# A change to a kernel

A Trainium2 kernel in raw Bass for eight cores. Each change is traced through the code before it is run; then its result is given, and at the end why.

## The inputs

From the reference program:

~~~python
kernel_name = 'mk_xattn_ffn_d2_seqx_r4_0f377d'
~~~

The reference program's inputs, by name, type and shape, before any split over the cores:

~~~text
x: float32 [2, 512, 1024]
ctx_4096: float32 [2, 1024, 1024]
mask_1x1xSxS2_ff0: float32 [1, 1, 512, 1024]
L0_xattn_x1_scale: float32 [1]
L0_xattn_x1_zp: float32 [1]
L0_xattn_x2_scale: float32 [1]
L0_xattn_x2_zp: float32 [1]
L0_ffn_W_base: float32 [1024, 1024]
L0_ffn_b_base: float32 [1024]
L0_ffn_W_router: float32 [8, 1024]
L0_ffn_lora_A: float32 [8, 16, 1024]
L0_ffn_lora_B: float32 [8, 1024, 16]
L1_xattn_q_proj_w: float32 [4096, 1024]
L1_xattn_k_proj_w: float32 [1024, 1024]
L1_xattn_v_proj_w: float32 [1024, 1024]
L1_xattn_o_proj_w: float32 [1024, 4096]
L1_xattn_q_norm_w: float32 [128]
L1_xattn_k_norm_w: float32 [128]
L1_ffn_A_w: float32 [512, 1024]
L1_ffn_B_w: float32 [1024, 512]
L1_ffn_Wq_w: float32 [16, 1024]
L1_ffn_keys: float32 [64, 16]
~~~

## The kernel

This version passes the check below. Parts that the changes do not touch are left out, as marked.

~~~python
from contextlib import ExitStack
import concourse.bass as bass
from concourse import mybir
F32 = mybir.dt.float32
F16 = mybir.dt.float16
I32 = mybir.dt.int32
BF16 = mybir.dt.bfloat16
ALU = mybir.AluOpType
ACT = mybir.ActivationFunctionType
NCORES = 8
P = 128
B = 2
S = 512
D = 1024
KV = 1024
KC = D // P
# ... lines 17 to 19 left out
HG = NH // NG
W512 = 512
NE, RANK = 8, 16
ER = NE * RANK
RA = NE + ER
NX, XR, RD = 64, 8, 16
BOT = NX * XR
BC = BOT // P
BLK = KC * W512
PIECES = 4
PIECE = BLK // PIECES
# ... lines 31 to 33 left out
WSC = 64.0
IWSC = 1.0 / WSC
# ... lines 36 to 39 left out
BIG = 3.0e38
SCALING_ONE = 2.0
SCALING_TWO = 2.0
PASSES = ((0, 0), (0, 1), (1, 0))
# ... lines 44 to 50 left out
UNIT_BANKS = 3
# ... lines 52 to 63 left out
FIRST, SPLITS = {}, []
for n, (name, _, _) in enumerate(ITEMS[:A_ITEM]):
    FIRST[name] = len(SPLITS)
# ... lines 67 to 80 left out
O_WITH = (2, 3, 5, 5, 6, 7, 8, 9, 10, 11, 11, 12, 13, 14, 15, 15)
FIRST_O = [name for name, _, _ in ITEMS].index("O0")
for g in range(NG):
    for c in range(PIECES):
        t = O_WITH[HG * g + c] if g < 4 else HG * g + c
# ... lines 86 to 91 stand in the diff
SPLIT_WITH[NH - 1] = (len(SPLITS) - 1,)
TILES = NH
AHEAD = 3
RING_E = 4
DIVIDED_BY_DVE = [t % HG == HG - 1 and t != 2 * HG - 1 for t in range(NH)]
# ... lines 97 to 105 left out
class Links:
    def __init__(self, eng, sem):
        self.eng, self.sem, self.n = eng, sem, 0
    def mark(self, ins):
        self.n += 1
        ins.then_inc(self.sem, 1)
    def wait(self):
        self.eng.wait_ge(self.sem, self.n)
    def __call__(self, ins):
        self.mark(ins)
        self.wait()
# ... lines 117 to 124 left out
def build(nc, x, ctx_kn, ctx_t, mask, quant, wblk, wra, lora_b, bias, normw, wqr, keys_t, out):
    with ExitStack() as mem:
        def sem(name):
            return mem.enter_context(nc.semaphore(name))
        def sb(name, shape, dt):
            return mem.enter_context(nc.sbuf_tensor(name, shape, dt))
# ... lines 131 to 154 left out
        wa_s = [k_mem[:, 2 * l * BLK:2 * l * BLK + KC * WIDE].rearrange("p (k n) -> p k n", k=KC) for l in range(2)]
# ... lines 156 to 163 left out
        maskt = sb("maskt", [P, KV], F32)
        ident = sb("ident", [P, P], F32)
        ident_b = sb("ident_b", [P, P], BF16)
        ones = sb("ones", [P, P], F16)
# ... lines 168 to 173 left out
        rs = sb("rs", [P, 2], F32)
        ss = sb("ss", [P, 2, 4, HG], F32)
        junk = sb("junk", [P, W512], BF16)
# ... lines 177 to 179 left out
        pick = sb("pick", [P, 8], F32)
        ex = sb("ex", [P, NE], F32)
        wts = sb("wts", [P, NE], F32)
        sc = sb("sc", [P, 4], F32)
        hg = sb("hg", [P, ER], F32)
# ... lines 185 to 191 stand in the diff
        w_mean = [sb(f"w_mean{l}", [P, HG], F16) for l in range(2)]
        sq_sum = sb("sq_sum", [P, 3], F32)
        rep2a, rep2b, ex2, gt = (c_mem[:, 4 * BOT + 2 * NX * i:4 * BOT + 2 * NX * (i + 1)].bitcast(F32)
                                      for i in range(4))
        zg = c_mem[:, 0:2 * BOT].bitcast(F32)
        zt = [c_mem[:, (2 + l) * BOT:(3 + l) * BOT].rearrange("p (k n) -> p k n", k=BC) for l in range(2)]
        psum = mem.enter_context(nc.psum_tensor("psum", [P, 8, W512], F32))
        bank = [psum[:, i, :] for i in range(8)]
        col_bank, prod_bank, low_bank = [bank[3], bank[4]], [bank[5], bank[6]], bank[7]
        c1_turned_bank = bank[5].bitcast(BF16).rearrange("p (k n) -> p k n", k=KT)
        turn_bank, share_bank = [bank[3], bank[4]], [bank[7], bank[2]]
        def value_bank(g, half=0):
            return bank[5 + half] if g == NG - 1 else bank[2]
        def score_bank(t):
            return 5 if t <= SINGLE or t % 2 == 0 else 0
        def normed_bank(m):
# ... lines 208 to 221 stand in the diff
        w_in = [sem(f"w_in{r}") for r in range(RING_W)]
        w_hi, w_lo = sem("w_hi"), sem("w_lo")
        half_in = {(kind, n, half): sem(f"{kind}_start{n}_{half}") for kind, n, half in FIRST_HALVES}
        start_hi, start_lo = sem("start_hi"), sem("start_lo")
        ct_in = [sem(f"ct_in{r}") for r in range(RING_T)]
        ct_hi, ct_lo = sem("ct_hi"), sem("ct_lo")
        cn_in = [sem(f"cn_in{r}") for r in range(RING_N)]
        c_lin, c_round, c2_done, c2_summed = sem("c_lin"), sem("c_round"), sem("c2_done"), sem("c2_summed")
        qc_done, v_links, gate = sem("qc_done"), sem("v_links"), sem("gate")
        unit_done, unit_used = sem("unit_done"), sem("unit_used")
        v_hi, sq_done = sem("v_hi"), sem("sq_done")
        turned, t_hi, t_lo = sem("turned"), sem("t_hi"), sem("t_lo")
        h_done = sem("h_done")
        x_lin, x_round, c1_done, c1_turned, c1_copied = (
            sem(n) for n in ("x_lin", "x_round", "c1_done", "c1_turned", "c1_copied"))
        prod_done = sem("prod_done")
        h_turned, h_hi, h_lo = sem("h_turned"), sem("h_hi"), sem("h_lo")
        low_done, exp_ask, exp_done = sem("low_done"), sem("exp_ask"), sem("exp_done")
        hg_done, hg_turned, hg_hi, hg_lo = sem("hg_done"), sem("hg_turned"), sem("hg_hi"), sem("hg_lo")
        half_done, base_done = sem("half_done"), sem("base_done")
        scored, masked, exped, recip = (sem(n) for n in ("scored", "masked", "exped", "recip"))
        normed = [sem("normed_act"), sem("normed_dve")]
# ... lines 244 to 252 stand in the diff
        def columns(q):
            return SMALL if q == FIRST["S"] else PIECE
        def staged(q):
            flat = stage[:, q % RING_W, 0:columns(q)]
            return flat.rearrange("p (k n) -> p k n", k=KC // PIECES) if SPLITS[q][0] == A_ITEM else flat
        def parts(q, l):
# ... lines 259 to 261 left out
            if item == A_ITEM:
                rows = KC // PIECES
                return wa_s[l][:, c * rows:(c + 1) * rows, NX:WIDE]
# ... lines 265 to 303 left out
        ADDED = [(g, 1) for g in range(NG - 2)] + [(NG - 2, 0), (NG - 2, 1)]
        def added(g, n):
            return ADDED.index((g, n)) + 1
        LAST_PIECES = ((0, slice(0, W512)), (1, slice(0, W512 // 2)), (1, slice(W512 // 2, W512)))
# ... lines 308 to 313 left out
        def y_piece(n, cols):
            return (bank[3] if cols.start else y_bank[n])[:, cols]
        with nc.Block() as block:
            @block.sync
            def _(sp):
                def load_w(q):
                    item, c = SPLITS[q]
                    name, blk, _ = ITEMS[item]
                    if q >= RING_W:
                        lo_wait(sp, q - RING_W)
# ... lines 324 to 327 left out
                    sp.dma_start(stage[:, q % RING_W, 0:columns(q)], src).then_inc(w_in[q % RING_W], 16)
                def load_ctx_t(t):
                    if t >= RING_T:
                        sp.wait_ge(ct_lo, t - RING_T + 1)
                    sp.dma_start(ct_f[t % RING_T], ctx_t[t, :, :]).then_inc(ct_in[t % RING_T], 16)
                def load_ctx(j):
                    if j >= RING_N:
                        sp.wait_ge(c2_done, j - RING_N + 1)
                    sp.dma_start(ctx_f[j % RING_N], ctx_kn[j, :, :]).then_inc(cn_in[j % RING_N], 16)
                for kind, n, half in FIRST_HALVES:
                    cols = start_columns(half)
                    if kind == "ct":
                        sp.dma_start(ct_f[n][:, cols], ctx_t[n, :, cols]).then_inc(half_in[kind, n, half], 16)
                    else:
                        first = n * PIECE + half * PIECE // 2
                        sp.dma_start(staged(n)[:, cols], wblk[ITEMS[0][1], :, first:first + PIECE // 2])\
                            .then_inc(half_in[kind, n, half], 16)
                load_ctx_t(RING_T)
                sp.dma_start(qp[:, :], quant).then_inc(const_in, 16)
                load_ctx_t(RING_T + 1)
                sp.dma_start(xa[:, :], x).then_inc(x_in, 16)
# ... lines 349 to 355 left out
                load_w(8)
                sp.dma_start(nw[:, :], normw).then_inc(norm_in, 16)
                load_ctx(6)
                load_w(9)
                load_ctx(7)
# ... lines 361 to 374 stand in the diff
                sp.wait_ge(out_sent, 16 * len(LAST_PIECES))
            @block.gpsimd
            def _(pool):
                nc.gpsimd.memset(ident[:, :], 0.0).then_inc(const_set, 1)
                nc.gpsimd.memset(ident_b[:, :], 0.0).then_inc(const_set, 1)
                nc.gpsimd.memset(ones[:, :], 1.0).then_inc(const_set, 1)
                nc.gpsimd.memset(off[:, :], -(RND + QMID)).then_inc(const_set, 1)
                pool.wait_ge(const_set, 4)
# ... lines 383 to 408 stand in the diff
                    item, c = SPLITS[q]
                    if c == 0:
                        slot_free(act, ITEMS[item][0])
                    if (item, c) == (A_ITEM, PIECES - 1):
                        act.wait_ge(scored, 5 * HG)
                    act.wait_ge(w_in[q % RING_W], 16 * loads_before(q, RING_W, STARTS))
                    if ITEMS[item][0] == "O7":
                        nc.scalar.activation(parts(q, 0), staged(q), ACT.Copy, scale=WSC,
                                             accum_out=w_sum[:, c:c + 1]).then_inc(w_hi, 1)
                    else:
                        nc.scalar.activation(parts(q, 0), staged(q), ACT.Copy, scale=WSC).then_inc(w_hi, 1)
                def ctx_high(t):
                    act.wait_ge(ct_in[t % RING_T], 16 * loads_before(t, RING_T, RING_T))
                    nc.scalar.activation(ctx_tile(0, t), ct_f[t % RING_T], ACT.Copy)\
# ... lines 423 to 429 left out
                def split_turned(n, banks):
                    for c in range(2):
                        act.wait_ge(h_turned, 2 * n + c + 1)
                        nc.scalar.activation(ht[0][:, 4 * c:4 * c + 4, :], banks[c].rearrange("p (k n) -> p k n", k=4),
                                             ACT.Copy).then_inc(h_hi, 1)
# ... lines 435 to 444 left out
                def unit(u):
# ... lines 446 to 456 left out
                    for j in range(HG):
                        ins = nc.scalar.activation(junk[:, j * P:(j + 1) * P], bank[u % UNIT_BANKS][:, j * P:(j + 1) * P],
                                                   ACT.Square, accum_out=ss[:, m % 2, 0, j:j + 1])
                    ins.then_inc(sq_done, 1)
                    if m and u < NU - LATE:
                        turned_high(m - 1)
                def between(u):
# ... lines 464 to 467 left out
                    if u == 2:
                        act.wait_ge(h_done, 1)
                        nc.scalar.activation(h[:, :], h[:, :], ACT.Relu, scale=qc[:, 0:1], bias=qp[:, 1:2])\
                            .then_inc(x_lin, 1)
                    if u == 3:
                        act.wait_ge(const_set, 6)
                        act.wait_ge(x_round, 1)
                        nc.scalar.activation(c1, h[:, :], ACT.Identity, bias=off[:, 0:1], accum_out=rs[:, 0:1])\
                            .then_inc(c1_done, 1)
                    if u == C1_TURN:
                        act.wait_ge(c1_turned, 1)
                        nc.scalar.activation(c1t, c1_turned_bank, ACT.Copy).then_inc(c1_copied, 1)
# ... lines 480 to 482 left out
                        act.wait_ge(exp_ask, 1)
                        nc.scalar.activation(ex[:, :], lg[:, 0:NE], ACT.Exp, bias=sc[:, 0:1]).then_inc(exp_done, 1)
                    if u == BASE1:
                        act.wait_ge(hg_turned, 1)
# ... lines 487 to 492 stand in the diff
                    nc.scalar.activation(prob[r], prob[r], ACT.Exp, bias=stat[:, 0, r:r + 1], scale=-1.0,
                                         accum_out=stat[:, 1, r:r + 1]).then_inc(exped, 1)
                def value_high(g, half=0):
                    act.wait_ge(o_done, g + half + 1)
# ... lines 497 to 499 left out
                    nc.scalar.activation(ot[g % 2][0][:, cols], value_bank(g, half)[:, cols], ACT.Copy).then_inc(o_hi, 1)
                def divide(t):
                    r = t % RING_E
                    act.wait_ge(recip, t + 1)
                    nc.scalar.activation(prob[r], prob[r], ACT.Copy, scale=stat[:, 2, r:r + 1]).then_inc(normed[0], 1)
                for kind, n, half in FIRST_HALVES:
                    cols = start_columns(half)
                    act.wait_ge(half_in[kind, n, half], 16)
                    if kind == "ct":
                        nc.scalar.activation(ctx_tile(0, n)[:, cols], ct_f[n][:, cols], ACT.Copy)\
# ... lines 510 to 524 left out
                for t in range(TILES):
# ... lines 526 to 534 left out
                    for c in range(2):
                        act.wait_ge(p_turned, 2 * t + c + 1)
                        nc.scalar.activation(pt[g % 2][0][:, 4 * c:4 * c + 4, i * P:(i + 1) * P],
                                             turn_bank[c].rearrange("p (k n) -> p k n", k=4), ACT.Copy).then_inc(p_hi, 1)
# ... lines 539 to 547 left out
                def square_sum(i):
# ... lines 549 to 552 left out
                    nc.scalar.activation(junk[:, cols], h_piece(i), ACT.Square, accum_out=sq_sum[:, i:i + 1])\
                        .then_inc(sq_summed, 1)
                def last_high(c):
                    act.wait_ge(h_turned, 5 + c)
                    nc.scalar.activation(ht[0][:, 4 * c:4 * c + 4, :], h4_bank[c].rearrange("p (k n) -> p k n", k=4),
                                         ACT.Copy).then_inc(h_hi, 1)
                square_sum(0)
                last_high(0)
                square_sum(1)
# ... lines 562 to 571 stand in the diff
                def low(q):
                    dve.wait_ge(w_hi, q + 1)
                    nc.vector.scalar_tensor_tensor(parts(q, 1), staged(q), WSC, parts(q, 0), ALU.mult, ALU.subtract)\
                        .then_inc(w_lo, 1)
                def ctx_low(t):
                    dve.wait_ge(ct_hi, t + 1)
                    nc.vector.tensor_tensor(ctx_tile(1, t), ct_f[t % RING_T],
                                            ctx_tile(0, t), ALU.subtract)\
                        .then_inc(ct_lo, 1)
                def ctx_round(j):
                    dve.wait_ge(c_lin, j + 1)
                    nc.vector.tensor_scalar(ctx_f[j % RING_N], ctx_f[j % RING_N], QMAX, RND, ALU.min, ALU.add)\
                        .then_inc(c_round, 1)
                def ctx_shift(j):
                    dve.wait_ge(c_round, j + 1)
                    nc.vector.tensor_scalar(c2[:, j, :], ctx_f[j % RING_N], RND + QMID, None, ALU.subtract)\
# ... lines 588 to 596 left out
                def whole_stats():
                    link.wait()
                    dve.sem_inc(gate, 1)
# ... lines 600 to 609 left out
                def split_turned(n, banks):
                    for c in range(2):
                        dve.wait_ge(h_hi, 2 * n + c + 1)
                        nc.vector.tensor_tensor(ht[1][:, 4 * c:4 * c + 4, :], banks[c].rearrange("p (k n) -> p k n", k=4),
                                                ht[0][:, 4 * c:4 * c + 4, :], ALU.subtract).then_inc(h_lo, 1)
                def turned_low(m):
# ... lines 616 to 618 left out
                    if kind == "K":
                        dst = [k[:, HG * b:HG * (b + 1), t * P:(t + 1) * P] for k in kt]
                        nc.vector.tensor_tensor(dst[1], src, dst[0], ALU.subtract).then_inc(t_lo, 1)
# ... lines 622 to 625 left out
                def unit(u):
                    kind, b, t = UNITS[u]
                    src = bank[u % UNIT_BANKS]
                    if kind == "V":
                        dve.wait_ge(v_hi, u + 1)
                        nc.vector.scalar_tensor_tensor(v[1][:, b, t, :], src, IWSC, v[0][:, b, t, :],
                                                       ALU.mult, ALU.subtract).then_inc(unit_used, 1)
# ... lines 633 to 646 left out
                def route():
                    dve.wait_ge(low_done, 1)
                    link(nc.vector.tensor_scalar(lg[:, 0:NE], low_bank[:, 0:NE], IWSC, None, ALU.mult))
                    dve.sem_inc(gate, 1)
# ... lines 651 to 653 left out
                    dve.sem_inc(gate, 1)
                    link(nc.vector.match_replace(rep[:, :], pick[:, :], lg[:, :], BIG))
                    dve.wait_ge(exp_done, 1)
                    link(nc.vector.scalar_tensor_tensor(wts[:, :], rep[:, 0:NE], BIG, ex[:, :], ALU.is_equal, ALU.mult,
                                                        accum_out=sc[:, 1:2]))
# ... lines 659 to 665 left out
                def between(u):
# ... lines 667 to 675 left out
                    if u == 2:
                        dve.wait_ge(x_lin, 1)
                        nc.vector.tensor_scalar(h[:, :], h[:, :], QMAX, RND, ALU.min, ALU.add).then_inc(x_round, 1)
# ... lines 679 to 687 left out
                    if u == PRODUCT:
# ... lines 689 to 697 left out
                        link.wait()
                        stats()
                    if u == PRODUCT + 1:
# ... lines 701 to 703 left out
                        link(nc.vector.tensor_tensor(xa[:, :], xa[:, :], biast, ALU.add))
# ... lines 705 to 708 left out
                    if u == BASE1:
                        dve.wait_ge(hg_hi, 1)
                        nc.vector.tensor_tensor(hgt[1][:, :], low_bank[:, 256:256 + ER], hgt[0][:, :], ALU.subtract)\
                            .then_inc(hg_lo, 1)
                    if u == LORA:
                        dve.wait_ge(base_done, 1)
                        for n in range(2):
                            link.mark(nc.vector.scalar_tensor_tensor(x_half(n), prod_bank[n], IWSC, x_half(n),
                                                                     ALU.mult, ALU.add))
                        link.wait()
                        stats()
# ... lines 720 to 725 stand in the diff
                for kind, n, half in FIRST_HALVES:
                    cols = start_columns(half)
                    firsts += not half
                    if not half:
                        dve.wait_ge(start_hi, firsts)
                    if kind == "ct":
                        if half:
                            dve.wait_ge(ct_hi, n + 1)
                        nc.vector.tensor_tensor(ctx_tile(1, n)[:, cols], ct_f[n][:, cols], ctx_tile(0, n)[:, cols],
                                                ALU.subtract).then_inc(ct_lo if half else start_lo, 1)
                    else:
                        if half:
                            dve.wait_ge(w_hi, n + 1)
                        nc.vector.scalar_tensor_tensor(parts(n, 1)[:, cols], staged(n)[:, cols], WSC, parts(n, 0)[:, cols],
                                                       ALU.mult, ALU.subtract).then_inc(w_lo if half else start_lo, 1)
# ... lines 741 to 743 left out
                link(nc.vector.tensor_scalar(qc[:, 2:3], qp[:, 1:2], -1.0, QMID, ALU.mult, ALU.add))
# ... lines 745 to 749 left out
                def add_mask(t):
# ... lines 751 to 754 left out
                    dve.sem_inc(gate, 1)
                    nc.vector.tensor_tensor_reduce(
                        out=prob[r].rearrange("p (n w) -> p n w", n=2), in0=psum[:, score_bank(t):score_bank(t) + 2, :],
                        in1=maskt[:, :].rearrange("p (n w) -> p n w", n=2), scale=-1.0, scalar=BIG,
                        op0=ALU.add, op1=ALU.min, accum_out=stat[:, 0, r:r + 1]).then_inc(masked, 1)
# ... lines 760 to 767 left out
                def value_low(g, half=0):
                    dve.wait_ge(o_hi, g + half + 1)
                    cols = value_columns(g, half)
                    nc.vector.tensor_tensor(ot[g % 2][1][:, cols], value_bank(g, half)[:, cols], ot[g % 2][0][:, cols],
                                            ALU.subtract).then_inc(o_lo, 1)
# ... lines 773 to 780 left out
                for u in range(NU - LATE):
                    unit(u)
                    between(u)
                    if u in SCORE_AFTER:
                        if SCORE_AFTER[u] == 0:
                            dve.wait_ge(mask_in, 16)
# ... lines 787 to 791 left out
                for t in range(TILES):
# ... lines 793 to 805 left out
                    for c in range(2):
                        part = [p[:, 4 * c:4 * c + 4, i * P:(i + 1) * P] for p in pt[g % 2]]
                        dve.wait_ge(p_hi, 2 * t + c + 1)
                        nc.vector.tensor_tensor(part[1], turn_bank[c].rearrange("p (k n) -> p k n", k=4), part[0],
                                                ALU.subtract).then_inc(p_lo, 1)
                    if t == TILES - 1:
                        value_low(NG - 1, 0)
                        dve.wait_ge(share_used, added(NG - 2, 0))
                        dve.sem_inc(gate, 1)
# ... lines 815 to 819 left out
                    for n, q in enumerate(SPLIT_WITH.get(t, ())):
# ... lines 821 to 826 left out
                nc.vector.scalar_tensor_tensor(w_mean[1][:, :], w_sum[:, :], 1.0 / D, w_mean[0][:, :],
                                               ALU.mult, ALU.subtract).then_inc(mean_lo, 1)
                share_add(NG - 2, 1)
                dve.wait_ge(share_used, added(NG - 2, 1))
                dve.sem_inc(gate, 1)
                half_stats(1)
                value_low(NG - 1, 1)
                whole_stats()
                first, first_w, first_eps, centre, gain = (st[:, i:i + 1] for i in (15, 16, 17, 18, 19))
                link(first_rsqrt(nc, st[:, 14:15], first))
# ... lines 837 to 843 stand in the diff
                    dve.wait_ge(share_done, 2 * (NG - 1) + i + 1)
                    n, cols = H_PIECES[i]
                    nc.vector.scalar_tensor_tensor(h_piece(i), last_share(n, cols), first_w, h_piece(i), ALU.mult, ALU.add)\
                        .then_inc(h_done, 1)
                def last_add(i):
                    n, cols = H_PIECES[i]
                    nc.vector.scalar_tensor_tensor(x_half(n)[:, cols], last_share(n, cols), IWSC, x_half(n)[:, cols],
                                                   ALU.mult, ALU.add).then_inc(last_used, 1)
                def last_low(c):
                    dve.wait_ge(h_hi, 5 + c)
                    nc.vector.tensor_tensor(ht[1][:, 4 * c:4 * c + 4, :], h4_bank[c].rearrange("p (k n) -> p k n", k=4),
                                            ht[0][:, 4 * c:4 * c + 4, :], ALU.subtract).then_inc(h_lo, 1)
                var, half_y, gain_w = st[:, 14:15], st[:, 13:14], st[:, 16:17]
                root = Links(dve, root_links)
# ... lines 858 to 870 left out
                def root_square():
                    root.mark(nc.vector.scalar_tensor_tensor(half_y, gain, -0.5, gain, ALU.mult, ALU.mult))
                def root_scale():
                    root.wait()
                    root.mark(nc.vector.tensor_tensor(half_y, half_y, var, ALU.mult))
                def root_step():
                    root.wait()
                    root.mark(nc.vector.scalar_tensor_tensor(gain, half_y, 1.5, gain, ALU.add, ALU.mult))
                def chain_wait():
                    link.wait()
                    dve.sem_inc(gate, 1)
# ... lines 882 to 884 left out
                root_step()
                root.wait()
                root_square()
                root_scale()
                root_step()
# ... lines 890 to 926 stand in the diff
                    dve.wait_ge(last_used, i + 1)
                    dve.wait_ge(y_done, i + 1)
                    nc.vector.scalar_tensor_tensor(x_half(n)[:, cols], y_piece(n, cols), sc2[:, 3:4], x_half(n)[:, cols],
                                                   ALU.mult, ALU.add).then_inc(y_added, 1)
            @block.tensor
            def _(pe):
                def product(dst, left, right, first=True, last=True):
                    n = len(left)
                    for k in range(n):
                        for l, r in PASSES:
                            ins = nc.tensor.matmul(dst, left[k][l], right[k][r], start=(first and k == 0 and (l, r) == PASSES[0]),
                                                   stop=(last and k == n - 1 and (l, r) == PASSES[-1]))
                    return ins
                def warm(dst, n):
                    for _ in range(n):
                        nc.tensor.matmul(dst, ones[:, :], ones[:, :].unsqueeze(1).broadcast_to([P, W512 // P, P]),
                                         start=True, stop=True)
                def turn_half(banks, c, done):
                    for j in range(4):
                        k = 4 * c + j
                        ins = nc.tensor.transpose(banks[c][:, j * P:(j + 1) * P], h[:, k * P:(k + 1) * P], ident[:, :])
                    ins.then_inc(done, 1)
# ... lines 949 to 953 left out
                def unit(u, chunks=range(KC)):
# ... lines 955 to 962 left out
                    if name == "Q0":
                        pe.wait_ge(h_lo, 4)
                    if u >= UNIT_BANKS:
                        pe.wait_ge(unit_used, u - UNIT_BANKS + 1)
                    for k in chunks:
                        if u == 0 and k < 2 * STARTS and k % 2 == 0:
                            pe.wait_ge(start_lo, first_half("w", k // 2))
                        elif (new and k % 2 == 0) or (u == 0 and k < 2 * STARTS):
                            lo_wait(pe, FIRST[name] + k // 2)
                        for l, r in PASSES:
                            left = ht[l][:, k, :] if kind == "Q" else ctx_s[l][:, t, k, :]
                            ins = nc.tensor.matmul(bank[u % UNIT_BANKS], left, w[r][:, k, :],
                                                   start=(k == 0 and (l, r) == PASSES[0]),
                                                   stop=(k == KC - 1 and (l, r) == PASSES[-1]))
                    if k == KC - 1:
                        ins.then_inc(unit_done, 1)
                def turn_unit(m):
# ... lines 980 to 982 left out
                    for j in range(HG):
                        ins = nc.tensor.transpose(normed_bank(m)[:, j * P:(j + 1) * P], kn[m % 2][:, j * P:(j + 1) * P],
                                                  ident[:, :])
                    ins.then_inc(turned, 1)
                def between(u):
                    wra_s, lb_s = small_views()
                    if u == C1_TURN:
                        pe.wait_ge(const_set, 6)
                        pe.wait_ge(c1_done, 1)
                        for k in range(KC):
                            ins = nc.tensor.transpose(c1_turned_bank[:, k, :], c1[:, k * P:(k + 1) * P], ident_b[:, :])
                        ins.then_inc(c1_turned, 1)
                    if u == PRODUCT:
# ... lines 996 to 998 left out
                        for n in range(2):
                            nc.tensor.matmul(col_bank[n], ones[:, :], c2_sum[:, n * W512:(n + 1) * W512], start=True, stop=True)
                            for k in range(KT):
                                ins = nc.tensor.matmul(prod_bank[n], c1t[:, k, :], c2[:, k, n * W512:(n + 1) * W512],
                                                       start=(k == 0), stop=(k == KT - 1))
                        ins.then_inc(prod_done, 1)
# ... lines 1005 to 1007 left out
                    if u == LOW:
                        pe.wait_ge(h_lo, 2)
                        lo_wait(pe, FIRST["S"])
                        product(low_bank[:, 0:RA], [[x[:, k, :] for x in ht] for k in range(KC)],
                                [[x[:, k, :] for x in wra_s] for k in range(KC)]).then_inc(low_done, 1)
                    for o, at in enumerate((LOW, BASE1)):
                        if u == at:
                            if o:
                                pe.wait_ge(hg_done, 1)
                                nc.tensor.transpose(low_bank[:, 256:256 + ER], hg[:, :], ident[:, :]).then_inc(hg_turned, 1)
                            w = blocks(f"B{o}", KC)
                            split_wait(pe, f"B{o}")
                            product(prod_bank[o], [[x[:, k, :] for x in ht] for k in range(KC)],
                                    [[x[:, k, :] for x in w] for k in range(KC)], last=False).then_inc(half_done, 1)
                    if u == LORA:
                        pe.wait_ge(hg_lo, 1)
                        lo_wait(pe, FIRST["S"] + 1)
                        for o in range(2):
                            ins = product(prod_bank[o], [[x[:, :] for x in hgt]],
                                          [[x[:, o * W512:(o + 1) * W512] for x in lb_s]], first=False)
                        ins.then_inc(base_done, 1)
# ... lines 1029 to 1040 stand in the diff
                        pe.wait_ge(t_lo, len(NORMED))
                    else:
                        pe.wait_ge(masked, t - 1)
                    for n in range(2):
                        for l, r in PASSES:
                            ins = nc.tensor.matmul(bank[score_bank(t) + n], qt[l][:, t, :],
                                                   kt[r][:, g, n * W512:(n + 1) * W512],
                                                   start=((l, r) == PASSES[0]), stop=((l, r) == PASSES[-1]))
                    ins.then_inc(scored, 1)
                def turn(t):
                    by_dve = DIVIDED_BY_DVE[t]
                    pe.wait_ge(normed[by_dve], DIVIDED_BY_DVE[:t + 1].count(by_dve))
                    for c in range(2):
# ... lines 1054 to 1057 left out
                        for j in range(4):
                            k = 4 * c + j
                            ins = nc.tensor.transpose(turn_bank[c][:, j * P:(j + 1) * P], prob[t % RING_E][:, k * P:(k + 1) * P],
                                                      ident[:, :])
                        ins.then_inc(p_turned, 1)
                def weigh(g, quarter):
# ... lines 1064 to 1069 left out
                    for k in (2 * quarter, 2 * quarter + 1):
                        for l, r in PASSES:
                            ins = nc.tensor.matmul(value_bank(g), v[l][:, g // HG, k, g % HG * P:(g % HG + 1) * P],
                                                   pt[g % 2][r][:, k, :], start=(k == 0 and (l, r) == PASSES[0]),
                                                   stop=(k == KT - 1 and (l, r) == PASSES[-1]))
                    if quarter == 3:
                        ins.then_inc(o_done, 1)
                def weigh_half(half):
# ... lines 1078 to 1080 left out
                    for k in range(KT):
                        for l, r in PASSES:
                            ins = nc.tensor.matmul(value_bank(g, half)[:, cols], v[l][:, g // HG, k, g % HG * P:(g % HG + 1) * P],
                                                   pt[g % 2][r][:, k, cols], start=(k == 0 and (l, r) == PASSES[0]),
                                                   stop=(k == KT - 1 and (l, r) == PASSES[-1]))
                    ins.then_inc(o_done, 1)
                def share(g, n):
# ... lines 1088 to 1092 left out
                    if g == 0 and n == 0:
                        for i in heads:
                            lo_wait(pe, SPLITS.index((FIRST_O, i)))
                            ins = product(share_bank[n], [[x[:, i * P:(i + 1) * P] for x in ot[g % 2]]],
                                          [[x[:, i, 0:W512] for x in w]], first=i == 0, last=False)
                        ins.then_inc(share_done, 1)
                        return
                    split_wait(pe, f"O{g}")
                    ins = product(share_bank[n], [[x[:, i * P:(i + 1) * P] for x in ot[g % 2]] for i in heads],
                                  [[x[:, i, n * W512:(n + 1) * W512] for x in w] for i in heads],
                                  first=g == 0 or (g - 1, n) in ADDED, last=(g, n) in ADDED)
                    ins.then_inc(share_done, 1)
# ... lines 1105 to 1141 left out
                def last_piece(i):
                    n, cols = H_PIECES[i]
                    product(last_share(n, cols), *last_parts(range(HG), n, cols)).then_inc(share_done, 1)
                def last_turn(c, chunks):
                    for k in chunks:
                        ins = nc.tensor.transpose(h4_bank[c][:, k % 4 * P:(k % 4 + 1) * P], h[:, k * P:(k + 1) * P], ident[:, :])
                    if k % 4 == 3:
                        ins.then_inc(h_turned, 1)
# ... lines 1150 to 1156 left out
                product(mean_bank, [[x[:, i * P:(i + 1) * P] for x in ot[(NG - 1) % 2]] for i in range(HG)],
                        [[x[:, i:i + 1] for x in w_mean] for i in range(HG)]).then_inc(mean_done, 1)
                product(share_bank[0], *last_parts(range(HG // 2, HG), 0, whole), first=False).then_inc(share_done, 1)
# ... lines 1160 to 1166 left out
                wb = blocks("B", BC)
                def z_pass(half, l, r, chunks=range(KC)):
                    first = half * (NX + BOT // 2)
                    dst = z_half[1] if half else z_bank[0][:, 0:NX + BOT // 2]
                    for k in chunks:
                        ins = nc.tensor.matmul(dst, ht[l][:, k, :], wa_s[r][:, k, first:(WIDE if half else NX + BOT // 2)],
# ... lines 1173 to 1179 stand in the diff
                pe.wait_ge(h_done, 6)
                last_turn(1, range(6, 8))
                z_pass(0, 0, 1, halves[0])
                pe.wait_ge(h_lo, 5)
                z_pass(0, 1, 0, halves[0])
                pe.wait_ge(h_hi, 6)
                z_pass(0, 0, 0, halves[1])
# ... lines 1187 to 1215 stand in the diff
           L1_ffn_A_w, L1_ffn_B_w, L1_ffn_Wq_w, L1_ffn_keys):
    import numpy as np
    import concourse.bacc as bacc
    from concourse.bass_utils import run_bass_kernel_spmd
    def blocks(w):
        return np.asarray(w).reshape(-1, W512, KC, P).transpose(0, 3, 2, 1).reshape(-1, P, BLK)
# ... lines 1222 to 1229 left out
    shared = {
        "quant": np.broadcast_to(np.concatenate(scalars, axis=1), (P, 4)),
        "wblk": wblk,
        "wra": ra.reshape(RA, KC, P).transpose(2, 1, 0).reshape(P, SMALL),
# ... lines 1234 to 1250 left out
    ins = [nc.dram_tensor(n, a.shape, mybir.dt.from_np(a.dtype), kind="ExternalInput").ap()
# ... lines 1252 to 1256 left out
~~~

## The check

Each version is built for the chip and then run in the instruction-level simulator with its race detector on. The run must end, and the outputs must be finite and agree with the reference within bounds. A version can fail by a data race, a semaphore race, a deadlock, NaN or inf, wrong values, a read of memory that it has not written, or a refusal by the build. The simulator fills memory that was never written with NaN and refuses most reads of bytes that still belong to an earlier tile. The race detector takes semaphore waits and drains, with what follows from them, as order. Queue order serves between TensorE's matmuls and transposes, except in the row-tile case below; on another engine it does not order a compute instruction's write after an earlier compute instruction's read, whatever the distance. It also counts as data races, when nothing orders them, two engines on one PSUM bank and 32-partition quadrant, reads included; two matmuls from different row tiles of one tiling mode into one bank and quadrant; and two Pool instructions in which different Q7 cores both read or both write the same 16 partitions, the cores being counted from each operand's start partition. A wait on an engine's compute instruction covers its earlier compute instructions. Most reads of SBUF or PSUM bytes last written under another tensor's name are refused, padding included.

## Change 1, to the kernel above

~~~diff
--- before.py
+++ after.py
@@ -86,6 +86,7 @@
         SPLIT_WITH[t] = SPLIT_WITH.get(t, ()) + (SPLITS.index((FIRST_O + g, c)),)
         if t in BESIDE_O:
             SPLIT_WITH[t] += (SPLITS.index(BESIDE_O[t]),)
+MIX_WITH = 27
 WIDE = NX + W512
 FIRST_O_END = SPLITS.index((FIRST_O, PIECES - 1))
 SPLIT_WITH[NH - 2] += SPLIT_WITH[NH - 1]
@@ -185,7 +186,7 @@
         hgt = [sb(f"hgt{l}", [P, ER], F16) for l in range(2)]
         stat = sb("stat", [P, 3, RING_E], F32)
         wq = sb("wq", [P, KC * RD], F32)
-        mix = sb("mix", [P, KC * NX], F32)
+        m_s = [sb(f"m_s{l}", [P, KC * NX], F16) for l in range(2)]
         m16 = sb("m16", [P, 2, 8], F32)
         sc2 = sb("sc2", [P, 4], F32)
         w_sum = sb("w_sum", [P, HG], F32)
@@ -208,14 +209,20 @@
             if m >= len(NORMED) - 2:
                 return bank[len(NORMED) - 1 - m]
             return bank[7] if m >= ONE_TURN else bank[3 + m % 2]
-        h4_bank, z_bank, zt_bank, y_bank = [bank[0], bank[1]], [bank[3], bank[4]], bank[5], [bank[0], bank[1]]
+        h4_bank, z_bank, y_bank = [bank[0], bank[1]], [bank[3], bank[4]], [bank[0], bank[1]]
+        GATED = (range(0, 1), range(1, 2), range(2, BC))
+        zt_bank = [bank[5], bank[6], bank[7]]
         z_half = [z_bank[0][:, NX:NX + BOT // 2], z_bank[1][:, BOT // 2:BOT]]
-        sco = z_bank[0][:, 0:NX]
+        mix_bank, sco = bank[6], z_bank[0][:, 0:NX]
         mean_bank = bank[4][:, 0:1]
-        def zt_half(l, half):
-            return zt[l][:, half * BC // 2:(half + 1) * BC // 2, :]
-        def zt_turned(half):
-            return zt_bank.rearrange("p (k n) -> p k n", k=BC)[:, half * BC // 2:(half + 1) * BC // 2, :]
+        def zt_part(l, i):
+            return zt[l][:, GATED[i].start:GATED[i].stop, :]
+        def zt_turned(i):
+            return zt_bank[i][:, 0:len(GATED[i]) * P].rearrange("p (k n) -> p k n", n=P)
+        def z_part(i):
+            first = z_half[GATED[i].start * 2 // BC]
+            start = GATED[i].start % (BC // 2) * P
+            return first[:, start:start + len(GATED[i]) * P]
         norm_in = sem("norm_in")
         const_in, const_set, x_in, bias_in, mask_in, router_in = (
             sem(n) for n in ("const_in", "const_set", "x_in", "bias_in", "mask_in", "router_in"))
@@ -244,9 +251,10 @@
         p_turned, p_hi, p_lo = sem("p_turned"), sem("p_hi"), sem("p_lo")
         o_done, o_hi, o_lo = sem("o_done"), sem("o_hi"), sem("o_lo")
         share_done, share_used, last_used = sem("share_done"), sem("share_used"), sem("last_used")
-        mix_scaled, mix_made, mix_summed, mix_split = (
-            sem(n) for n in ("mix_scaled", "mix_made", "mix_summed", "mix_split"))
-        exp2_ask, exp2_done, z_done, zg_done = sem("exp2_ask"), sem("exp2_done"), sem("z_done"), sem("zg_done")
+        wq_turned, wq_copied, mix_clear, mix_done, mix_hi, mix_lo, mix_moved = (
+            sem(n) for n in ("wq_turned", "wq_copied", "mix_clear", "mix_done", "mix_hi", "mix_lo", "mix_moved"))
+        exp2_ask, exp2_biased, exp2_done, z_done, zg_done = (
+            sem(n) for n in ("exp2_ask", "exp2_biased", "exp2_done", "z_done", "zg_done"))
         z_turned, z_hi, z_lo = sem("z_turned"), sem("z_hi"), sem("z_lo")
         y_done, y_added, out_sent = sem("y_done"), sem("y_added"), sem("out_sent")
         mean_lo, mean_done, sq_summed, root_links = sem("mean_lo"), sem("mean_done"), sem("sq_summed"), sem("root_links")
@@ -361,14 +369,12 @@
                 sp.dma_start(biast, bias).then_inc(bias_in, 16)
                 for q in range(10, len(SPLITS)):
                     load_w(q)
-                    if q == FIRST["Q2"] + 1:
+                    if q == FIRST["K1"]:
+                        sp.dma_start(maskt[:, :], mask).then_inc(mask_in, 16)
                         sp.dma_start(wq[:, :], wqr).then_inc(router_in, 16)
-                        sp.wait_ge(h_turned, 4)
-                        sp.dma_start(h[:, :], keys_t.rearrange("r e -> (r e)").unsqueeze(0).broadcast_to([P, RD * NX]))\
-                            .then_inc(router_in, 16)
-                    if q == FIRST["Q6"]:
-                        sp.wait_ge(mix_summed, RD)
-                        sp.dma_start(maskt[:, :], mask).then_inc(mask_in, 16)
+                        sp.wait_ge(mix_clear, 1)
+                        for k in range(KC):
+                            sp.dma_start(h[k * RD:(k + 1) * RD, k * NX:(k + 1) * NX], keys_t).then_inc(router_in, 16)
                 for i, (n, cols) in enumerate(LAST_PIECES):
                     sp.wait_ge(y_added, i + 1)
                     sp.dma_start(out[:, n * W512 + cols.start:n * W512 + cols.stop], x_half(n)[:, cols]).then_inc(out_sent, 16)
@@ -383,26 +389,13 @@
                 for m in (ident, ident_b):
                     nc.gpsimd.affine_select(out=m[:, :], in_=m[:, :], compare_op=ALU.not_equal, fill=1.0, base=0,
                                             pattern=[[-1, P]], channel_multiplier=1).then_inc(const_set, 1)
-                pool.wait_ge(router_in, 32)
-                nc.gpsimd.tensor_scalar(wq[:, :], wq[:, :], WSC, None, ALU.mult).then_inc(mix_scaled, 1)
-                pool.wait_ge(mix_scaled, 1)
-                mix_s, prod_s = (m[:, :].rearrange("p (k n) -> p k n", k=KC) for m in (mix, maskt[:, 0:KC * NX]))
-                for r in range(RD):
-                    row = h[:, r * NX:(r + 1) * NX].unsqueeze(1).broadcast_to([P, KC, NX])
-                    factors = wq[:, :].rearrange("p (k r) -> p k r", k=KC)[:, :, r:r + 1].broadcast_to([P, KC, NX])
-                    if r:
-                        pool.wait_ge(mix_summed, r)
-                    nc.gpsimd.tensor_tensor(prod_s if r else mix_s, row, factors, ALU.mult).then_inc(mix_made, 1)
-                    pool.wait_ge(mix_made, r + 1)
-                    if r == 0:
-                        pool.sem_inc(mix_summed, 1)
-                    else:
-                        nc.gpsimd.tensor_tensor(mix_s, mix_s, prod_s, ALU.add).then_inc(mix_summed, 1)
-                pool.wait_ge(mix_summed, RD)
+                pool.wait_ge(h_turned, 4)
+                nc.gpsimd.memset(h[:, 0:KC * NX], 0.0).then_inc(mix_clear, 1)
+                pool.wait_ge(mix_lo, 1)
                 pool.wait_ge(scored, TILES // 2)
-                nc.gpsimd.tensor_copy(wa_s[0][:, :, 0:NX], mix_s).then_inc(mix_split, 1)
-                pool.wait_ge(mix_split, 1)
-                nc.gpsimd.tensor_tensor(wa_s[1][:, :, 0:NX], mix_s, wa_s[0][:, :, 0:NX], ALU.subtract).then_inc(mix_split, 1)
+                for l in range(2):
+                    nc.gpsimd.tensor_copy(wa_s[l][:, :, 0:NX], m_s[l][:, :].rearrange("p (k n) -> p k n", k=KC))\
+                        .then_inc(mix_moved, 1)
             @block.scalar
             def _(act):
                 def high(q):
@@ -487,6 +480,12 @@
                         nc.scalar.activation(hgt[0][:, :], low_bank[:, 256:256 + ER], ACT.Copy).then_inc(hg_hi, 1)
                     if u == H3_TURN:
                         split_turned(1, prod_bank)
+                    if u == MIX_WITH - 1:
+                        act.wait_ge(wq_turned, 1)
+                        nc.scalar.activation(hg[:, :], mix_bank[:, 0:KC * RD], ACT.Copy).then_inc(wq_copied, 1)
+                    if u == MIX_WITH:
+                        act.wait_ge(mix_done, 1)
+                        nc.scalar.activation(m_s[0][:, :], mix_bank, ACT.Copy, scale=WSC).then_inc(mix_hi, 1)
                 def exp(t):
                     r = t % RING_E
                     act.wait_ge(masked, t + 1)
@@ -562,10 +561,12 @@
                 square_sum(2)
                 last_high(1)
                 act.wait_ge(exp2_ask, 1)
+                nc.scalar.activation(sc2[:, 0:1], m16[:, 0, 0:1], ACT.Copy, scale=rs[:, 0:1]).then_inc(exp2_biased, 1)
+                act.wait_ge(exp2_biased, 1)
                 nc.scalar.activation(ex2, sco, ACT.Exp, scale=st[:, 16:17], bias=sc2[:, 0:1]).then_inc(exp2_done, 1)
-                for half in range(2):
-                    act.wait_ge(z_turned, half + 1)
-                    nc.scalar.activation(zt_half(0, half), zt_turned(half), ACT.Copy).then_inc(z_hi, 1)
+                for i in range(len(GATED)):
+                    act.wait_ge(z_turned, i + 1)
+                    nc.scalar.activation(zt_part(0, i), zt_turned(i), ACT.Copy).then_inc(z_hi, 1)
             @block.vector
             def _(dve):
                 link = Links(dve, v_links)
@@ -720,6 +721,10 @@
                         normalise()
                     if u == H3_TURN:
                         split_turned(1, prod_bank)
+                    if u == MIX_WITH:
+                        dve.wait_ge(mix_hi, 1)
+                        nc.vector.scalar_tensor_tensor(m_s[1][:, :], mix_bank, WSC, m_s[0][:, :],
+                                                       ALU.mult, ALU.subtract).then_inc(mix_lo, 1)
                 link.mark(nc.vector.memset(lg[:, :], -BIG))
                 link(nc.vector.memset(pick[:, :], -BIG))
                 firsts = 0
@@ -837,7 +842,6 @@
                 link(nc.vector.tensor_scalar(first_w, first, IWSC, None, ALU.mult))
                 link(nc.vector.tensor_scalar(first_eps, first, first, LN_EPS, ALU.mult, ALU.mult))
                 dve.wait_ge(mean_done, 1)
-                dve.wait_ge(mix_split, 2)
                 link(nc.vector.scalar_tensor_tensor(centre, mean_bank, IWSC, st[:, 12:13], ALU.mult, ALU.add))
                 link(nc.vector.tensor_scalar(h[:, :], xa[:, :], centre, first, ALU.subtract, ALU.mult))
                 def h_add(i):
@@ -890,37 +894,39 @@
                 root.wait()
                 root_square()
                 root_scale()
+                root_step()
+                root.wait()
+                root.mark(nc.vector.tensor_scalar(gain_w, gain, IWSC, None, ALU.mult))
+                root(nc.vector.tensor_scalar(rs[:, 0:1], gain, -IWSC, None, ALU.mult))
                 dve.wait_ge(z_done, 1)
                 dve.sem_inc(gate, 1)
                 link.mark(nc.vector.max(m16[:, 0, :], sco))
-                root_step()
-                chain_wait()
+                link.wait()
+                dve.sem_inc(exp2_ask, 1)
                 link.mark(nc.vector.match_replace(rep2a, m16[:, 0, :], sco, -BIG))
-                root.wait()
-                root(nc.vector.tensor_scalar(gain_w, gain, IWSC, None, ALU.mult))
-                nc.vector.tensor_scalar(sc2[:, 0:1], m16[:, 0, 0:1], -1.0, gain_w, ALU.mult, ALU.mult).then_inc(exp2_ask, 1)
                 chain_wait()
                 link.mark(nc.vector.max(m16[:, 1, :], rep2a))
                 chain_wait()
                 link(nc.vector.match_replace(rep2b, m16[:, 1, :], rep2a, -BIG))
                 dve.wait_ge(exp2_done, 1)
-                link(nc.vector.scalar_tensor_tensor(gt, rep2b, -BIG, ex2, ALU.is_equal, ALU.mult,
-                                                    accum_out=sc2[:, 1:2]))
-                def gate_z(half):
-                    experts, cols = slice(half * NX // 2, (half + 1) * NX // 2), slice(half * BOT // 2, (half + 1) * BOT // 2)
-                    dve.wait_ge(z_done, half + 1)
-                    nc.vector.scalar_tensor_tensor(zg[:, cols].rearrange("p (e r) -> p e r", r=XR),
-                                                   z_half[half].rearrange("p (e r) -> p e r", r=XR), IWSC,
-                                                   gt[:, experts].unsqueeze(2).broadcast_to([P, NX // 2, XR]),
+                link(nc.vector.scalar_tensor_tensor(gt, rep2b, -BIG, ex2, ALU.is_equal, ALU.mult))
+                def gate_z(i):
+                    experts = slice(GATED[i].start * P // XR, GATED[i].stop * P // XR)
+                    dve.wait_ge(z_done, 1 + (GATED[i].start >= BC // 2))
+                    nc.vector.scalar_tensor_tensor(zg[:, GATED[i].start * P:GATED[i].stop * P].rearrange("p (e r) -> p e r", r=XR),
+                                                   z_part(i).rearrange("p (e r) -> p e r", r=XR), IWSC,
+                                                   gt[:, experts].unsqueeze(2).broadcast_to([P, len(GATED[i]) * P // XR, XR]),
                                                    ALU.mult, ALU.mult).then_inc(zg_done, 1)
-                def gated_low(half):
-                    dve.wait_ge(z_hi, half + 1)
-                    nc.vector.tensor_tensor(zt_half(1, half), zt_turned(half), zt_half(0, half), ALU.subtract)\
-                        .then_inc(z_lo, 1)
+                def gated_low(i):
+                    dve.wait_ge(z_hi, i + 1)
+                    nc.vector.tensor_tensor(zt_part(1, i), zt_turned(i), zt_part(0, i), ALU.subtract).then_inc(z_lo, 1)
                 gate_z(0)
+                gate_z(1)
                 gated_low(0)
-                gate_z(1)
                 gated_low(1)
+                gate_z(2)
+                link(nc.vector.scalar_tensor_tensor(rep2a, rep2b, -BIG, ex2, ALU.is_equal, ALU.mult, accum_out=sc2[:, 1:2]))
+                gated_low(2)
                 link(nc.vector.reciprocal(sc2[:, 2:3], sc2[:, 1:2]))
                 link(nc.vector.tensor_scalar(sc2[:, 3:4], sc2[:, 2:3], gain, SCALING_TWO * IWSC, ALU.mult, ALU.mult))
                 for i, (n, cols) in enumerate(LAST_PIECES):
@@ -1029,12 +1035,20 @@
                     if u == H3_TURN:
                         pe.wait_ge(h_done, 3)
                         turn_rows(prod_bank, h_turned)
+                    if u == MIX_WITH - 1:
+                        pe.wait_ge(router_in, 16 * (KC + 1))
+                        pe.wait_ge(h_lo, 4)
+                        nc.tensor.transpose(mix_bank[:, 0:KC * RD], wq[:, :], ident[:, :]).then_inc(wq_turned, 1)
+                    if u == MIX_WITH:
+                        pe.wait_ge(wq_copied, 1)
+                        nc.tensor.matmul(mix_bank, hg[:, :], h[:, 0:KC * NX], start=True, stop=True).then_inc(mix_done, 1)
                 def score(t):
                     g = t // HG
                     if t % HG == 0:
                         pe.wait_ge(t_lo, max(NORMED.index(LAST_UNIT["K", g // HG]), NORMED.index(LAST_UNIT["Q", g])) + 1)
                     if t == 0:
                         pe.wait_ge(h_lo, 4)
+                        pe.wait_ge(mix_lo, 1)
                     elif t <= SINGLE:
                         pe.wait_ge(masked, t)
                     elif t == SINGLE + 1:
@@ -1173,7 +1187,7 @@
                                                start=(k == 0 and (l, r) == (0, 0)), stop=(k == KC - 1 and (l, r) == (1, 0)))
                     return ins
                 split_wait(pe, "A")
-                pe.wait_ge(mix_split, 2)
+                pe.wait_ge(mix_moved, 2)
                 halves = range(KC // 2), range(KC // 2, KC)
                 pe.wait_ge(h_hi, 5)
                 z_pass(0, 0, 0, halves[0])
@@ -1187,29 +1201,30 @@
                 z_pass(0, 0, 1, halves[1])
                 pe.wait_ge(h_lo, 6)
                 z_pass(0, 1, 0, halves[1]).then_inc(z_done, 1)
-                def turn_z(half):
-                    pe.wait_ge(zg_done, half + 1)
+                def turn_z(i):
+                    pe.wait_ge(zg_done, i + 1)
                     pe.wait_ge(last_used, 3)
-                    for k in range(half * BC // 2, (half + 1) * BC // 2):
-                        ins = nc.tensor.transpose(zt_bank[:, k * P:(k + 1) * P], zg[:, k * P:(k + 1) * P], ident[:, :])
+                    for j, k in enumerate(GATED[i]):
+                        ins = nc.tensor.transpose(zt_bank[i][:, j * P:(j + 1) * P], zg[:, k * P:(k + 1) * P], ident[:, :])
                     ins.then_inc(z_turned, 1)
-                def y_half(n, half, cols=slice(0, W512)):
-                    pe.wait_ge(z_lo, half + 1)
-                    ks = range(half * BC // 2, (half + 1) * BC // 2)
-                    return product(y_piece(n, cols), [[x[:, k, :] for x in zt] for k in ks],
-                                   [[x[:, k, n * W512 + cols.start:n * W512 + cols.stop] for x in wb] for k in ks],
-                                   first=half == 0, last=half == 1)
+                def y_part(n, cols, i):
+                    pe.wait_ge(z_lo, i + 1)
+                    return product(y_piece(n, cols), [[x[:, k, :] for x in zt] for k in GATED[i]],
+                                   [[x[:, k, n * W512 + cols.start:n * W512 + cols.stop] for x in wb] for k in GATED[i]],
+                                   first=i == 0, last=i == len(GATED) - 1)
                 z_pass(1, 0, 0)
                 z_pass(1, 0, 1)
+                turn_z(0)
+                turn_z(1)
                 z_pass(1, 1, 0).then_inc(z_done, 1)
-                turn_z(0)
                 split_wait(pe, "B")
-                y_half(0, 0)
-                turn_z(1)
-                for n, cols in LAST_PIECES[1:]:
-                    y_half(n, 0, cols)
                 for n, cols in LAST_PIECES:
-                    y_half(n, 1, cols).then_inc(y_done, 1)
+                    y_part(n, cols, 0)
+                    y_part(n, cols, 1)
+                    if n == 0:
+                        turn_z(2)
+                for n, cols in LAST_PIECES:
+                    y_part(n, cols, 2).then_inc(y_done, 1)
 def kernel(x, ctx_4096, mask_1x1xSxS2_ff0, L0_xattn_x1_scale, L0_xattn_x1_zp, L0_xattn_x2_scale, L0_xattn_x2_zp,
            L0_ffn_W_base, L0_ffn_b_base, L0_ffn_W_router, L0_ffn_lora_A, L0_ffn_lora_B, L1_xattn_q_proj_w,
            L1_xattn_k_proj_w, L1_xattn_v_proj_w, L1_xattn_o_proj_w, L1_xattn_q_norm_w, L1_xattn_k_norm_w,
~~~

### Trace

1. The hunks in order.
   - `MIX_WITH = 27` is a new unit index.
   - `mix` F32 [P,512] becomes two F16 `m_s` of [P,512]: 2048 bytes against 2 × 1024.
   - `zt_bank` becomes banks 5, 6, 7. `GATED` has parts 0, 1 and 2..3. `mix_bank` is bank 6 and `sco` stays in bank 3.
   - Semaphores: `wq_turned`, `wq_copied`, `mix_clear`, `mix_done`, `mix_hi`, `mix_lo`, `mix_moved` and `exp2_biased` appear. `mix_scaled`, `mix_made`, `mix_summed` and `mix_split` go.
   - SP: mask, `wq` and eight key blocks are loaded behind `FIRST["K1"]`, the keys after `mix_clear`.
   - Pool: a memset of `h[:, 0:512]`, then two copies into `wa_s`.
   - ACT: copies of bank 6 into `hg` and `m_s[0]`, a new bias instruction into `sc2`, and three `zt` copies.
   - DVE: `m_s[1]`. The `mix_split` wait goes. The chain around `exp2_ask` is reordered, and gating runs in three parts.
   - PE: transpose of `wq`, mix matmul, a `mix_lo` wait in `score(0)`, a `mix_moved` wait, and three-part turns and y products.

2. Space: 2048 bytes per partition leave and 2048 come in, so there is no growth.

3. Do the mix shapes and operands hold? The key blocks go to `h[k*RD:(k+1)*RD, k*NX:(k+1)*NX]`: k=0 rows 0..15, columns 0..63; k=3 rows 48..63, columns 192..255; k=7 rows 112..127, columns 448..511. The memset wrote every other byte of `h[:, 0:512]`. `wq` [P,128] is transposed into bank 6 and copied to `hg` [P,128] F32. The matmul `hg`.T @ `h[:, 0:512]` has 128 contraction rows and 512 fp32 outputs, one bank. Row 16k+r of `hg` holds `wq[:, 16k+r]`, and block k selects it, so the sum over r is the old mix. `scale=WSC` restores the scaling. The value is the same.

4. Are the accesses of `h` and `hg` ordered? Pool has `pool.wait_ge(h_turned, 4)`, so the PE transposes that read `h` are done. SP waits `mix_clear` 1. PE waits `router_in` at 16 × 9 = 144, which is one `wq` load and eight key loads, so only the full count passes. `hg` was read by the transpose at `BASE1`, an earlier PE instruction, and ACT's copy follows `wq_turned`, which covers it. DVE later writes `h` after `dve.wait_ge(mean_done, 1)`. The mean product comes after the mix matmul on PE, so that read is covered.

5. Is bank 6 free? PE waits `h_lo` 4 before the transpose, so both readers of the turned halves are done: DVE's subtraction follows `h_hi`. ACT copies after `wq_turned`, and the matmul waits `wq_copied`. ACT reads after `mix_done`, and DVE reads after `mix_hi`. The first score in banks 5 and 6 waits `mix_lo` 1. Each hand-over has a wait.

6. Can SP's `mix_clear` wait close a cycle? It stands after `load_w(FIRST["K1"])` and needs the fourth `h_turned`, from `H3_TURN`. The item order and the value of `H3_TURN` are in left-out lines. The printed lines show no cycle.

7. Does dropping `dve.wait_ge(mix_split, 2)` lose an order? It kept the Pool product away from `h` before DVE's rewrite. Pool now touches `h` only in the memset. That precedes `mix_clear`, the key loads and `router_in`, and so PE's matmul and `mean_done`. The chain replaces the wait. Pool's copies into `wa_s` follow `mix_lo`, and PE waits `mix_moved` 2.

8. The exponent chain. DVE now issues `link.mark(nc.vector.max(m16[:, 0, :], sco))`, `link.wait()`, `dve.sem_inc(exp2_ask, 1)`, and then `link.mark(nc.vector.match_replace(rep2a, m16[:, 0, :], sco, -BIG))`. ACT does `act.wait_ge(exp2_ask, 1)`, the bias copy, `act.wait_ge(exp2_biased, 1)`, and then `activation(ex2, sco, ACT.Exp, ...)`. The bias is m16 × `rs`. `rs` is −gain·IWSC, and it was waited for by `root(...)`, so the value and the order of `m16`, `rs` and `gain_w` hold.

9. Is anything ordering the two reads of `sco`? `sco` is `z_bank[0][:, 0:NX]`, bank 3, all 128 partitions. The `match_replace` reads it on DVE after `exp2_ask` has risen, so ACT's wait does not cover it. In the removed lines, `exp2_ask` rode on the `sc2` instruction issued after that `match_replace`, and a wait on that instruction covers it.

10. Could DVE wait for ACT the other way? DVE's next waits are `chain_wait()`, which waits on its own `v_links`, and `dve.wait_ge(exp2_done, 1)`, which stands after both `match_replace` calls. `exp2_biased` is waited for only by ACT. So ACT's Exp and DVE's `match_replace` both read bank 3 in all four quadrants with no path between them. The Trainium skill's page "PSUM — Partial Sum Buffer" says ScalarE and VectorE on one bank and quadrant collide, reads against reads included, and asks for guarding by bank. The bias copy on ACT gives time but no order.

11. The tail. `gate_z(0)` and `gate_z(1)` read bank 3 after `exp2_done`, while `z_pass(1, ...)` writes bank 4. `turn_z(0)` needs `zg_done` 1, which needs `z_done` 1 only, so there is no cycle with the second `z_done`. Part 2 has start 2, `z_half[1]`, columns 0..255, with `z_done` 2. The y piece in bank 3 waits `z_lo` 1, whose instruction comes after both early gates. `rep2a` is rewritten after its reader was linked. `y_part` runs parts 0, 1, 2 with `first` only at 0. These hold.

12. Weighing: the mix path is guarded by `mix_lo`, `router_in` and `mean_done`. The certain fault is the pair in steps 9 and 10, unordered on every schedule and independent of left-out lines. The forecast is a data race as a PSUM bank conflict on bank 3 between ACT's Exp and DVE's first `match_replace`. The only earlier possibility is the unseen load order in step 6.

Verdict before the run: it fails with a data race (chance of passing: 4 in 100).

### Result

The version failed with a data race.

~~~text
PsumBankConflict: PSUM bank conflict (core 0): Activation READ(psum) and the earlier DVE READ(psum) both use PSUM bank 3, partitions 0-31, and nothing orders them: the earlier instruction is DVE instruction #767 and engine Activation is only synchronized with DVE instructions through #766.
Prior Instruction I-2720 : DVE MatchReplace out=[dt.float32@c_mem_set+1024:[[8192, 128], [1, 64]]] in=[dt.float32@m16_set:[[16, 128], [1, 8]], dt.float32@psum_set+1536:[[4096, 128], [1, 64]]] imm_value=-3e+38  update:S[v_links]++1
Current Instruction I-1140 : ACT Activation wait:S[exp2_biased]>=1 out=[dt.float32@c_mem_set+1152:[[8192, 128], [1, 64]]] in=[dt.float32@psum_set+1536:[[4096, 128], [1, 64]], dt.float32@sc2_set:[[4, 128], [1, 1]], dt.float32@st_set+16:[[20, 128], [1, 1]], 0] func=ActivationFunctionType.Exp  update:S[exp2_done]++1
~~~

## Trying a fix

Steps 9 and 10 found it. DVE #767 is the `match_replace` into `rep2a`, reading `sco` in bank 3; Activation's order through #766 stops at the `max` before `exp2_ask`. The repair raises `exp2_ask` after a `link.wait()` that counts #767, so `exp2_biased` and Exp follow it.

~~~diff
--- before.py
+++ after.py
@@ -902,8 +902,8 @@
                 dve.sem_inc(gate, 1)
                 link.mark(nc.vector.max(m16[:, 0, :], sco))
+                chain_wait()
+                link.mark(nc.vector.match_replace(rep2a, m16[:, 0, :], sco, -BIG))
                 link.wait()
                 dve.sem_inc(exp2_ask, 1)
-                link.mark(nc.vector.match_replace(rep2a, m16[:, 0, :], sco, -BIG))
-                chain_wait()
                 link.mark(nc.vector.max(m16[:, 1, :], rep2a))
                 chain_wait()
~~~

Exp now starts after both DVE reads of `sco`, and the next DVE reads of bank 3, in `gate_z`, wait `exp2_done`. No count but `gate` keeps its place in doubt: it still rises once, and `exp2_ask` once. DVE waits only for its own links, so no cycle forms. The second `max` writes other columns of `m16` than the bias copy reads. The three-part tail, not yet reached by the first run, is the remaining risk. Chance of passing: 87 in 100.

The patched version passed the check.

The run confirms that Exp now follows the first `match_replace`, and that the tail passes in the simulator; the patched version was not run on a chip. The patch cures the fault. The try's remark on `gate` was wrong: in the lines of the diff `gate` rises three times, before the patch as after it, once directly and twice through `chain_wait()`. The patch gives up the overlap of the bias copy, which touches no PSUM, with that `match_replace`. Waiting for `exp2_done` before the first `match_replace` would also separate the reads, at the cost of running the DVE chain after Exp.

## Why change 1 failed

The deciding rule is in the check's text and on the Trainium skill's PSUM page: two engines on one bank and 32-partition quadrant conflict, reads against reads included.

Before the change, `exp2_ask` rode on a DVE instruction issued after the first `match_replace`, so ACT's wait covered that read.

A chip would be harmed if the two reads overlap: the PSUM page measured a collision error with status 1004 and mostly wrong data for colliding reads, ScalarE with VectorE included. Whether they overlap in this kernel's timing was not measured.

The trace in hindsight. The forecast was right, and by the right cause: steps 8 to 10 led to the pair that the message names, and they hold.

Recounted: `router_in` 16 × 9 = 144 and the 2048 bytes agree with the code.

Step 6 rested on left-out lines; the patched version keeps those loads and ran to its end, so no deadlock arose there. Its pass also bears out, in the simulator, the mix path of steps 3 to 5 and 7 and the tail of step 11.

To carry over. When a change moves a signal to another engine ahead of an instruction that reads or writes a PSUM bank, check whether the signalled engine then touches the same bank and quadrant, reads included. If it does, a wait or a chain of waits must order the two accesses, in one direction or the other.
